# A change to a kernel

A Trainium2 kernel in raw Bass. Each change is traced through the code before it is run; then its result is given, and at the end why.

## The inputs

From the reference program:

~~~python
kernel_name = 'mk_flamingo_gated_d1_seqx_r4_4a680b'
~~~

The reference program's inputs, by name, type and shape:

~~~text
x: float32 [16, 256, 256]
ctx_1024: float32 [16, 256, 256]
g_xattn: float32 [1]
g_ffn: float32 [1]
L0_xattn_Wq: float32 [256, 256]
L0_xattn_bq: float32 [256]
L0_xattn_Wk: float32 [256, 256]
L0_xattn_bk: float32 [256]
L0_xattn_Wv: float32 [256, 256]
L0_xattn_bv: float32 [256]
L0_xattn_Wo: float32 [256, 256]
L0_xattn_bo: float32 [256]
L0_ffn_w_gate: float32 [768, 256]
L0_ffn_w_up: float32 [768, 256]
L0_ffn_w_down: float32 [256, 768]
~~~

## The kernel

This version passes the check below. Parts that the changes do not touch are left out, as marked.

~~~python
from contextlib import ExitStack
import concourse.bass as bass
from concourse import mybir
ALU = mybir.AluOpType
ACT = mybir.ActivationFunctionType
AX = mybir.AxisListType
F32 = mybir.dt.float32
F16 = mybir.dt.float16
I16 = mybir.dt.int16
I32 = mybir.dt.int32
U16 = mybir.dt.uint16
RMAX = bass.bass_isa.ReduceOp.absmax
P = 128
# ... lines 14 to 16 left out
MS = 64.0
HD = 16
NH = 16
PAIRS = NH // 2
QMAX = 32767.0
BLOCK = 32
LEVELS = 65536.0
def attention(nc, t, x, ctx, out):
# ... lines 25 to 34 stand in the diff
    rec_dram = nc.dram_tensor("rec_dram", (2, 4, 4 * S), F32, kind="Internal").ap()
    with ExitStack() as es:
        def sb(name, shape, dt):
            return es.enter_context(nc.sbuf_tensor(name, shape, dt))
        def pb(name, shape, dt):
            return es.enter_context(nc.psum_tensor(name, shape, dt))
        def sem(name):
            return es.enter_context(nc.semaphore(name))
        ident = sb("ident", [P, P], F32)
        wfall = sb("wfall", [P, 3, 2, D], F32)
        wf = {n: wfall[:, i] for i, n in enumerate("qkv")}
        wh = {n: sb("wh_" + n, [P, 2, D], F16) for n in "qkv"}
        wl = {n: sb("wl_" + n, [P, 2, D], F16) for n in "qkv"}
        wof = sb("wof", [P, 2, D], F32)
        woh = sb("woh", [P, 2, D], F16)
        wol = sb("wol", [P, 2, D], F16)
# ... lines 51 to 54 left out
        bo = sb("bo", [P, D], F32)
        tbo = sb("tbo", [P, D], F32)
# ... lines 57 to 61 left out
        xt = sb("xt", [P, 3, KT, D], F32)
        ct = sb("ct", [P, 2, 2, S], F32)
        xn = sb("xn", [P, KT, D], F32)
# ... lines 65 to 68 left out
        xh = sb("xh", [P, 2, S], F16)
        xl = sb("xl", [P, 2, S], F16)
        ch = sb("ch", [P, 2, S], F16)
        cl = sb("cl", [P, 2, S], F16)
        qk = sb("qk", [P, 4, 2, S], F16)
        kst = sb("kst", [97, 3, PAIRS, S], F16)
        qst = sb("qst", [97, 3, 2, PAIRS, S], F16)
# ... lines 76 to 79 left out
        ot = sb("ot", [P, 2, 2, 2, S], F32)
        den = sb("den", [P, 32], F32)
        rec = sb("rec", [P, 32], F32)
        recb = sb("recb", [P, 2, S], F32)
        at = sb("at", [P, 2, 2, S], F32)
        ah = sb("ah", [P, 2, S], F16)
        al = sb("al", [P, 2, S], F16)
        xr = sb("xr", [P, 2, KT, D], F32)
        xb = sb("xb", [P, KT, D], F32)
        y = sb("y", [P, KT, D], F32)
# ... lines 90 to 93 left out
        lmaxs = sb("lmaxs", [P, NB], F32)
        lmax = sb("lmax", [P, 1], F32)
        F = t["w_gate"].shape[0]
        NW = F * D // P
# ... lines 98 to 109 left out
        misc = [pb(f"misc{i}", [P, 2, S], F32) for i in range(2)]
        ident_set = sem("ident_set")
        vt_set = sem("vt_set")
        ones_set = sem("ones_set")
# ... lines 114 to 124 left out
        bias_scaled = sem("bias_scaled")
        gate_done = sem("gate_done")
        gate_scaled = sem("gate_scaled")
# ... lines 128 to 147 left out
        xn_ready = sem("xn_ready")
        xt_done = sem("xt_done")
        xh_done = sem("xh_done")
        xl_done = sem("xl_done")
        ch_done = sem("ch_done")
        cl_done = sem("cl_done")
        q_done = sem("q_done")
        qh_done = sem("qh_done")
        ql_done = sem("ql_done")
        k_done = sem("k_done")
        kh_done = sem("kh_done")
        kl_done = sem("kl_done")
        v_done = sem("v_done")
        v_taken = sem("v_taken")
        stack_loaded = [sem(f"stack_loaded{i}") for i in range(2)]
# ... lines 163 to 165 left out
        top_done = [sem(f"top_done{i}") for i in range(2)]
# ... lines 167 to 171 left out
        den_loaded = sem("den_loaded")
        rec_done = sem("rec_done")
        rec_written = sem("rec_written")
        rec_loaded = sem("rec_loaded")
        packed = [sem(f"packed{i}") for i in range(2)]
        at_done = sem("at_done")
        ah_done = sem("ah_done")
        al_done = sem("al_done")
        xr_loaded = [sem(f"xr_loaded{i}") for i in range(2)]
        xb_done = sem("xb_done")
        o_done = sem("o_done")
        y_done = sem("y_done")
        y_stored = sem("y_stored")
        stats2_done = sem("stats2_done")
        mv2_done = sem("mv2_done")
        ve2_done = sem("ve2_done")
        rstd2_done = sem("rstd2_done")
        ln_done = sem("ln_done")
# ... lines 190 to 208 stand in the diff
            def load_x(b):
                if b >= 3:
                    sp.wait_ge(xn_ready, b - 2)
                sp.dma_start(xt[:, b % 3], xv[b]).then_inc(x_loaded[b % 3], 16)
            def load_c(b):
                if b >= 2:
                    sp.wait_ge(cl_done, b - 1)
                    sp.wait_ge(ch_done, b - 1)
                sp.dma_start(ct[:, b % 2], cv[b]).then_inc(c_loaded[b % 2], 16)
            def load_weights(i):
                name, cols = (("w_gate", D), ("w_up", D), ("w_down", F))[i]
                sp.dma_start(wn[i].rearrange("p (f d) -> p f d", d=cols),
                             t[name].rearrange("(f p) d -> p f d", p=P)).then_inc(wn_loaded[i], 16)
            def stack_q(b):
                n = b % 3
                sp.wait_ge(ql_done, b + 1)
                if b >= 3:
                    sp.wait_ge(st_done, UNITS * (b - 2))
                sp.wait_ge(qst_zeroed, min(b + 1, 3))
                for r in range(2):
                    for d, i in enumerate((0, 0, 1)):
                        lo = 32 * d + r
                        sp.dma_start(qst[lo:lo + 31:2, n, r].rearrange("p j q -> p (j q)"),
                                     qk[r:P:2, i].rearrange("p h q -> p (h q)")).then_inc(stack_loaded[b % 2], 16)
            def stack_k(b):
                n = b % 3
                sp.wait_ge(kl_done, b + 1)
                for d, i in enumerate((2, 3, 2)):
                    sp.dma_start(kst[32 * d:32 * d + 32, n].rearrange("p j q -> p (j q)"),
                                 qk[:, i].rearrange("p h q -> p (h q)")).then_inc(stack_loaded[b % 2], 16)
            def load_tops(b, hf):
                sp.wait_ge(top_done[hf], b + 1)
                for r in range(2):
                    sp.dma_start(qst[96:97, b % 3, r, QA * hf:QA * hf + QA, :], mrow[QA * r:QA * r + QA, hf, :]
                                 ).then_inc(top_loaded[hf], 16)
            load_x(0)
            for n in "qkv":
                sp.dma_start(wf[n], t["w" + n].rearrange("(t p) e -> p t e", p=P)).then_inc(w_loaded, 16)
            load_c(0)
            load_x(1)
            sp.dma_start(bqk[:, 0, :], t["bq"]).then_inc(b_loaded, 16)
            sp.dma_start(bqk[:, 1, :], t["bk"]).then_inc(b_loaded, 16)
            load_c(1)
            load_weights(0)
            sp.dma_start(gx[:], t["gx"].rearrange("(o d) -> o d", o=1).broadcast_to((P, 1))).then_inc(g_loaded, 16)
            sp.dma_start(gf[:], t["gf"].rearrange("(o d) -> o d", o=1).broadcast_to((P, 1))).then_inc(g_loaded, 16)
            sp.dma_start(bo[:], t["bo"].rearrange("(o d) -> o d", o=1).broadcast_to((P, D))).then_inc(bo_loaded, 16)
# ... lines 256 to 265 stand in the diff
                    sp.wait_ge(ot_taken, 2 * b + 2)
# ... lines 267 to 273 stand in the diff
                    if b >= 2:
                        sp.wait_ge(at_done, b - 1)
# ... lines 276 to 282 stand in the diff
                    sp.dma_start(recb[:].rearrange("p u q -> p (u q)"),
                                 rec_dram[b % 2].rearrange("c (v o w) -> (c v) o w", v=2, o=1).broadcast_to((8, HD, 2 * S))
                                 ).then_inc(rec_loaded, 16)
# ... lines 286 to 300 stand in the diff
                if g == PREP[2] - 20:
                    sp.wait_ge(w_low, 1)
                    load_weights(2)
            sp.wait_ge(y_stored, 16 * NB)
        @block.tensor
        def _(pe):
            def split_product(o, lh, ll, rh, rl):
# ... lines 308 to 322 left out
            def turn_weights(i, k):
# ... lines 324 to 329 left out
                for f in range(6):
                    if i < 2:
                        at0 = f * D + half_ * P
# ... lines 333 to 336 left out
            def values(b, u):
# ... lines 338 to 340 left out
                if u == 0:
                    pe.wait_ge(v_taken, b + 1)
# ... lines 343 to 350 left out
            for g in STEPS:
                it, j = divmod(g, PAIRS)
                if 0 <= it + 1 < NB:
                    b = it + 1
                    if j == 0:
                        pe.wait_ge(stack_loaded[b % 2], 144 * (b // 2 + 1))
                    for tt in range(KT):
# ... lines 358 to 360 left out
                        for r in range(2):
                            mm = nc.tensor.matmul(s_ps[tt][:, r, :], qst[0:96, b % 3, r, j, tt * P:(tt + 1) * P],
                                                  kst[0:96, b % 3, j, :], start=True, stop=True)
                        mm.then_inc(s_done, 1)
                if 0 <= it < NB:
                    b = it
                    if g == 0:
                        pe.wait_ge(ones_set, 1)
# ... lines 369 to 373 left out
                    for kt in range(KT):
# ... lines 375 to 377 left out
                        nc.tensor.matmul(st_ps[u % 3][:], kst[:, b % 3, j, kt * P:(kt + 1) * P],
                                         qst[:, b % 3, :, j, :], start=True, stop=True).then_inc(st_done, 1)
                if (b := batch(g, V)) is not None:
                    pe.wait_ge(kl_done, before(g, K))
                    pe.wait_ge(v_taken, b)
                    pe.wait_ge(cl_done, b + 1)
                    pe.wait_ge(weights_low, 3)
                    to = bank(g)
                    for tt in range(KT):
                        mm = split_product(to[:, tt, :], lambda k: ch[:, k, tt * P:(tt + 1) * P],
# ... lines 388 to 394 stand in the diff
                    pe.wait_ge(wo_low, 1)
                    to = bank(g)
                    for tt in range(KT):
                        mm = split_product(to[:, tt, :], lambda k: ah[:, k, tt * P:(tt + 1) * P],
                                           lambda k: al[:, k, tt * P:(tt + 1) * P],
                                           lambda k: woh[:, k, :], lambda k: wol[:, k, :])
                    mm.then_inc(o_done, 1)
                if (b := batch(g, Q)) is not None:
                    pe.wait_ge(y_done, before(g, PROJ))
                    pe.wait_ge(ql_done, b)
                    pe.wait_ge(xl_done, b + 1)
                    pe.wait_ge(weights_low, 3)
                    project(bank(g), "q", xh, xl, q_done)
                if (b := batch(g, K)) is not None:
                    pe.wait_ge(top_done[0], before(g, TOP0))
                    pe.wait_ge(kl_done, b)
                    pe.wait_ge(cl_done, b + 1)
                    project(bank(g), "k", ch, cl, k_done)
                if g == -12:
                    pe.wait_ge(bv_spread, 1)
                    pe.wait_ge(wo_loaded, 32)
                    for u in range(2):
                        mm = nc.tensor.matmul(pv_ps[:, 0, :], bvw[:, u, :], wof[:, u, :], start=u == 0, stop=u == 1)
                    mm.then_inc(bvo_done, 1)
                if (b := batch(g, 2)) is not None:
                    if b == 0:
                        pe.wait_ge(gate_scaled, 2)
                        pe.wait_ge(vt_set, 2)
                    values(b, 0)
                if (b := batch(g, 4)) is not None:
                    values(b, 1)
                if (b := batch(g, 6)) is not None:
                    values(b, 2)
                if (b := batch(g, 8)) is not None:
                    values(b, 3)
                if (b := batch(g, TURN)) is not None:
                    pe.wait_ge(top_done[1], before(g, TOP1))
                    pe.wait_ge(xl_done, b)
                    pe.wait_ge(xn_ready, b + 1)
                    to = bank(g)
                    for d in range(2):
                        for tt in range(KT):
                            mm = nc.tensor.transpose(to[:, d, tt * P:(tt + 1) * P], xn[:, tt, d * P:(d + 1) * P], ident[:])
                    mm.then_inc(xt_done, 1)
                if (b := batch(g, TOP0)) is not None:
                    pe.wait_ge(xl_done, before(g, TURN))
                    pe.wait_ge(max_done, UNITS * b + UNITS // 2)
                    turn_tops(b, 0, bank(g))
                if (b := batch(g, TOP1)) is not None:
                    pe.wait_ge(ql_done, before(g, Q))
                    pe.wait_ge(max_done, UNITS * b + UNITS)
                    turn_tops(b, 1, bank(g))
                for i in range(3):
                    if g in (PREP[i] + 5, PREP[i] + 6):
                        if i == 0:
                            pe.wait_ge(ident16_set, 1)
                        else:
                            pe.wait_ge(max_done, UNITS * NB)
                        for k in range(2):
                            turn_weights(i, 2 * (g - PREP[i] - 5) + k)
        @block.scalar
        def _(act):
            def high(i, frm, done):
                for e in range(2):
                    op = nc.scalar.activation(qk[:, 2 * i, e, :], frm[:, e, :], ACT.Identity, bias=bqk_s[:, i, e:e + 1])
                op.then_inc(done, 1)
            def take(b, v):
                act.wait_ge(pv_done, 4 * b + 2 * v + 2)
                if b >= 2:
                    act.wait_ge(at_done, b - 1)
                nc.scalar.copy(ot[:, b % 2, v], pv_ps[:]).then_inc(ot_taken, 1)
            def tops(b, hf):
                act.wait_ge(top_turned[hf], b + 1)
                if b:
                    act.wait_ge(top_loaded[hf], 32 * b)
                frm = bank(PAIRS * b + (TOP0, TOP1)[hf])
                nc.scalar.activation(mrow[:, hf, :], frm[0:8, 0, :], ACT.Copy, scale=1.0 / MS).then_inc(top_done[hf], 1)
            def keep_weights(i, k):
                act.wait_ge(w_turned, 4 * i + k + 1)
                part, half_ = k // 2, k % 2
                frm = (s_ps if i else st_ps)[k % 2][:].rearrange("p a b -> p (a b)").bitcast(F16)[:, 0:F]
                if i < 2:
                    dst = t[("wgt", "wut")[i]][:, part, half_]
                else:
                    dst = t["wdt"][:, part, 3 * half_:3 * half_ + 3].rearrange("p f d -> p (f d)")
                nc.scalar.copy(dst, frm).then_inc(w_kept, 1)
            act.wait_ge(w_loaded, 48)
            for n in "qkv":
# ... lines 483 to 488 stand in the diff
                        act.wait_ge(pv_done, 4 * b + j // 2 - 1)
                    for kt in range(KT):
                        u = UNITS * b + KT * j + kt
# ... lines 492 to 505 stand in the diff
                    act.wait_ge(vt_set, 2)
# ... lines 507 to 531 stand in the diff
                if g == -13:
                    act.wait_ge(g_loaded, 32)
                    nc.scalar.activation(tg[:], gx[:], ACT.Tanh).then_inc(gate_done, 1)
                    nc.scalar.activation(t["tgf"][:], gf[:], ACT.Tanh).then_inc(gate_done, 1)
                    act.wait_ge(wo_loaded, 32)
                    nc.scalar.activation(woh[:], wof[:], ACT.Copy, scale=WS).then_inc(wo_high, 1)
                for i in range(3):
                    if g == PREP[i] + 3:
# ... lines 540 to 542 left out
                        nc.scalar.copy(wq[:, i % 2, 0], wn[i]).then_inc(w_high, 1)
                    if g in (PREP[i] + 5, PREP[i] + 6):
                        for k in range(2):
                            keep_weights(i, 2 * (g - PREP[i] - 5) + k)
        @block.vector
        def _(dve):
            def normal_stats(b):
                dve.wait_ge(x_loaded[b % 3], 16 * (b // 3 + 1))
                for tt in range(KT):
                    nc.vector.bn_stats(stats[:, tt, :], xt[:, b % 3, tt, :]).then_inc(stats_done, 1)
                if b:
                    dve.wait_ge(xn_ready, b)
                dve.wait_ge(stats_done, KT * (b + 1))
                for tt in range(KT):
                    nc.vector.bn_aggr(mv[:, tt, :], stats[:, tt, :]).then_inc(mv_done, 1)
            def blocks(a):
                return a.rearrange("p (k w) -> p k w", w=BLOCK)
            def wide(a):
                return a[:].rearrange("p (k o) -> p k o", o=1).broadcast_to((P, NBLK, BLOCK))
            def block_scales(i):
# ... lines 563 to 565 left out
                nc.vector.tensor_scalar(bs[:], bm[:], 1.0 / 7.0, 1e-12, ALU.mult, ALU.max).then_inc(blk_scaled, 1)
                dve.wait_ge(blk_scaled, 2 * i + 1)
                nc.vector.reciprocal(bi[:], bs[:]).then_inc(blk_inv, 1)
                nc.vector.tensor_scalar(bf[:], bs[:], FS, None, ALU.mult).then_inc(blk_scaled, 1)
            def to_integers(i):
                dve.wait_ge(blk_inv, i + 1)
                nc.vector.tensor_tensor(blocks(wi[:]), blocks(wn[i]), wide(bi), ALU.mult).then_inc(w_int, 1)
                dve.wait_ge(w_int, i + 1)
                nc.vector.tensor_scalar(wi[:], wi[:], 7.0, -8.0, ALU.min, ALU.max).then_inc(w_clipped, 1)
            def from_integers(i):
                dve.wait_ge(w_clipped, i + 1)
                dve.wait_ge(blk_scaled, 2 * i + 2)
                nc.vector.tensor_tensor(blocks(wn[i]), blocks(wi[:]), wide(bf), ALU.mult).then_inc(w_real, 1)
            def low_weights(i):
                dve.wait_ge(w_high, i + 1)
                nc.vector.tensor_tensor(wq[:, i % 2, 1], wn[i], wq[:, i % 2, 0], ALU.subtract).then_inc(w_low, 1)
            def low(i, frm, done):
                for e in range(2):
                    op = nc.vector.scalar_tensor_tensor(out=qk[:, 2 * i + 1, e, :], in0=frm[:, e, :],
                                                        scalar=bqk_s[:, i, e:e + 1], in1=qk[:, 2 * i, e, :],
                                                        op0=ALU.add, op1=ALU.subtract)
                op.then_inc(done, 1)
            nc.vector.memset(half[:], -0.5).then_inc(half_set, 1)
            nc.vector.memset(qst[:, 1].rearrange("p r j q -> p (r j q)").bitcast(I32), 0).then_inc(qst_zeroed, 1)
            normal_stats(0)
            dve.wait_ge(rstd_done, 1)
            for tt in range(KT):
                op = nc.vector.tensor_scalar(xn[:, tt, :], xt[:, 0, tt, :], mv[:, tt, 0:1], rstd[:, tt:tt + 1],
                                             ALU.subtract, ALU.mult)
            op.then_inc(xn_ready, 1)
            nc.vector.memset(qst[:, 2].rearrange("p r j q -> p (r j q)").bitcast(I32), 0).then_inc(qst_zeroed, 1)
            for n, m in zip("qkv", range(3)):
                dve.wait_ge(weights_high, m + 1)
                nc.vector.scalar_tensor_tensor(out=wl[n][:], in0=wf[n][:], scalar=WS, in1=wh[n][:],
                                               op0=ALU.mult, op1=ALU.subtract).then_inc(weights_low, 1)
            dve.wait_ge(b_loaded, 32)
            nc.vector.tensor_scalar(bqk_s[:], bqk[:], WS, None, ALU.mult).then_inc(bias_scaled, 1)
            dve.wait_ge(bias_scaled, 1)
            for g in STEPS:
                it, j = divmod(g, PAIRS)
                if 0 <= it + 1 < NB:
                    b = it + 1
                    for tt in range(KT):
                        dve.wait_ge(s_done, UNITS * b + KT * j + tt + 1)
# ... lines 610 to 660 stand in the diff
                                          ).then_inc(bv_spread, 1)
                    dve.wait_ge(ident_set, 2)
                    nc.vector.tensor_copy(t["ident16"][:], ident[:]).then_inc(ident16_set, 1)
                if g == -10:
                    dve.wait_ge(gate_done, 1)
                    nc.vector.tensor_scalar(tgs[:], tg[:], 1.0 / WS, None, ALU.mult).then_inc(gate_scaled, 1)
                    dve.wait_ge(bvo_done, 1)
                    dve.wait_ge(bo_loaded, 16)
                    nc.vector.tensor_tensor(tbo[:], pv_ps[:, 0, :], bo[:], ALU.add).then_inc(gate_scaled, 1)
                    dve.wait_ge(gate_scaled, 2)
                    nc.vector.tensor_scalar(tbo[:], tbo[:], tg[:, 0:1], None, ALU.mult).then_inc(gate_scaled, 1)
                    dve.wait_ge(wo_high, 1)
                    nc.vector.scalar_tensor_tensor(out=wol[:], in0=wof[:], scalar=WS, in1=woh[:], op0=ALU.mult,
                                                   op1=ALU.subtract).then_inc(wo_low, 1)
                for i in range(3):
                    if g == PREP[i]:
                        block_scales(i)
                    if g == PREP[i] + 1:
                        to_integers(i)
                    if g == PREP[i] + 2:
                        from_integers(i)
                    if g == PREP[i] + 4:
                        low_weights(i)
            dve.wait_ge(lnmax_done, NB)
            nc.vector.tensor_reduce(lmax[:], lmaxs[:], AX.X, ALU.max).then_inc(lmax_done, 1)
        @block.gpsimd
        def _(pool):
            def root(var, eps_out, out_, first, second, b):
                nc.gpsimd.tensor_scalar(eps_out[:], var, EPS, 1.0, ALU.add, ALU.mult).then_inc(first, 1)
                pool.wait_ge(first, b + 1)
                nc.gpsimd.tensor_tensor(out_[:], eps_out[:], half[:], ALU.pow).then_inc(second, 1)
            def normalise(b):
                pool.wait_ge(mv_done, KT * (b + 1))
                root(mv[:, :, 1], ve, rstd, ve_done, rstd_done, b)
                if b:
                    pool.wait_ge(rstd_done, b + 1)
                    pool.wait_ge(xt_done, b)
                    for tt in range(KT):
                        op = nc.gpsimd.tensor_scalar(xn[:, tt, :], xt[:, b % 3, tt, :], mv[:, tt, 0:1],
                                                     rstd[:, tt:tt + 1], ALU.subtract, ALU.mult)
                    op.then_inc(xn_ready, 1)
            nc.gpsimd.memset(ident[:], 0.0).then_inc(ident_set, 1)
            pool.wait_ge(ident_set, 1)
            nc.gpsimd.affine_select(out=ident[:], in_=ident[:], compare_op=ALU.not_equal, fill=1.0, base=0,
                                    pattern=[[-1, P]], channel_multiplier=1).then_inc(ident_set, 1)
            nc.gpsimd.memset(qst[:, 0].rearrange("p r j q -> p (r j q)").bitcast(I32), 0).then_inc(qst_zeroed, 1)
            pool.wait_ge(half_set, 1)
            normalise(0)
# ... lines 709 to 723 stand in the diff
                        pool.wait_ge(rstd2_done, b + 1)
# ... lines 725 to 747 stand in the diff
def feed_forward(nc, t, out):
    NB, S, D = out.shape
    F = t["w_gate"].shape[0]
    KT = S // P
    DT = D // P
    FT = F // P
    CB = 2
    CW = CB * S
    NC = NB // CB
    PR = FT // 2
    ov = out.rearrange("b (p t) d -> b p t d", t=KT)
    with ExitStack() as es:
# ... lines 760 to 770 left out
        ps = es.enter_context(nc.psum_tensor("pairs", [P, 4, 2, CW], F32))
        xi = h3[:].rearrange("p d f w -> p (d f w)")[:, 0:2 * CB * KT * D].bitcast(I16).rearrange(
# ... lines 773 to 829 left out
        def _(pe):
            def turn(c, d):
                pe.wait_ge(x_int, c + 1)
                bank = ps[:, 3, d].bitcast(F16)
                for e in range(DT):
                    for k in range(CB * KT):
                        mm = nc.tensor.transpose(bank[:, e * CW + k * P:e * CW + (k + 1) * P],
# ... lines 837 to 868 left out
            def down(c, d):
                for b in range(CB):
                    pe.wait_ge(h3_done, CB * c + b + 1)
                    pe.wait_ge(z_done, CB * c + b + 1)
                    for tt in range(KT):
                        tok = (b * KT + tt) * P
                        terms = [(l, h, f) for l, h in ((0, 0), (0, 1), (1, 0)) for f in range(FT)]
                        for n, (l, h, f) in enumerate(terms):
# ... lines 877 to 882 left out
                            mm = nc.tensor.matmul(ps[:, 2 + d, b, tt * D:(tt + 1) * D], lh, wdt[:, h, f, :],
# ... lines 884 to 888 left out
        def _(act):
            act.sem_inc(g_kept, PR)
            act.sem_inc(qu_done, PR)
            def high(c, d):
                act.wait_ge(xt_turned, c + 1)
                nc.scalar.copy(xq[:, 0, c], ps[:, 3, d].bitcast(I16).rearrange("p (e w) -> p e w", e=DT)
                               ).then_inc(xt_high, 1)
            high(0, 0)
            def keep(c, d):
                if ahead(c, 1):
                    high(c + 1, 1 - d)
                for p in range(PR):
                    act.wait_ge(g_done, held(act, PR * c + p + 1))
                    nc.scalar.copy(gb[:, c, 2 * p:2 * p + 2, :], ps[:, p]).then_inc(g_kept, 1)
# ... lines 903 to 940 left out
            def last(c, d):
                for b in range(CB):
# ... lines 943 to 947 left out
                    nc.scalar.copy(h3[:, d, :, tok], ib[:, d, :, tok]).then_inc(h3_done, 1)
            rounds(nc.scalar, 0, NC - 1, last)
        @block.vector
        def _(dve):
# ... lines 952 to 956 left out
            def scale(m, unit, imm, s, k):
                linked(nc.vector.tensor_scalar(col(TMP), m, unit, imm / QMAX, ALU.mult, ALU.mult))
                linked(nc.vector.tensor_scalar(col(s), col(TMP), 1e-12, None, ALU.max))
                linked(nc.vector.reciprocal(col(TMP), col(s)))
                linked(nc.vector.tensor_scalar(col(k), col(TMP), unit, imm, ALU.mult, ALU.mult))
# ... lines 962 to 966 left out
            linked(nc.vector.tensor_scalar(col(SX), t["lmaxall"][:], 1.0 / QMAX, 1e-12, ALU.mult, ALU.max))
            linked(nc.vector.reciprocal(col(KX), col(SX)))
            def integers(c, d):
                nc.vector.tensor_scalar(xi[:, d].rearrange("p b t e -> p b (t e)"), words[:, bass.ds(CB * c, CB)],
                                        col(KX), None, ALU.mult).then_inc(x_int, 1)
            def low(c, d):
                dve.wait_ge(xt_high, c + 1)
                nc.vector.tensor_tensor(xq[:, 1, c], ps[:, 3, d].bitcast(I16).rearrange("p (e w) -> p e w", e=DT),
                                        xq[:, 0, c], ALU.subtract).then_inc(xt_low, 1)
# ... lines 976 to 979 left out
            low(0, 0)
            dve.wait_ge(xt_turned, 1)
            integers(2, 0)
            def gate_max(c, d):
                if ahead(c, 1):
                    low(c + 1, 1 - d)
# ... lines 986 to 1001 left out
            def gated(c, d):
                dve.wait_ge(sq_done, c + 1)
                for p in range(PR + 1):
                    if p < PR:
                        nc.vector.tensor_tensor(gb[:, c, 2 * p:2 * p + 2], ia[:, d, 2 * p:2 * p + 2],
                                                ib[:, d, 2 * p:2 * p + 2].bitcast(U16), ALU.mult).then_inc(p2_done, 1)
# ... lines 1008 to 1027 left out
            def products(c, d):
                for p in range(PR + 1):
                    if p < PR:
                        dve.wait_ge(q2_done, PR * c + p + 1)
                        dve.wait_ge(qu_done, PR * c + p + 1 + PR)
                        nc.vector.tensor_tensor(gb[:, c, 2 * p:2 * p + 2], ia[:, d, 2 * p:2 * p + 2],
                                                ib[:, d, 2 * p:2 * p + 2], ALU.mult).then_inc(p3_done, 1)
# ... lines 1035 to 1041 left out
            nc.vector.tensor_tensor(col(KD), col(S2), col(SU), ALU.mult).then_inc(p3_max, 1)
# ... lines 1043 to 1045 left out
            linked(nc.vector.tensor_scalar(col(KD), col(S3), t["tgf"][:, 0:1], 1.0 / FS, ALU.mult, ALU.mult))
            def last_low(c, d):
                for b in range(CB):
# ... lines 1049 to 1051 left out
                    nc.vector.tensor_tensor(ia[:, d, :, tok].bitcast(F16), ib[:, d, :, tok], h3[:, d, :, tok],
                                            ALU.subtract).then_inc(l3_done, 1)
            def residual(c, d):
                for b in range(CB):
                    dve.wait_ge(y_loaded[d], 8 * (c - d) + 16)
                    dve.wait_ge(d_done, CB * c + b + 1 + 2 * CB)
                    nc.vector.scalar_tensor_tensor(out=yb[:, d, b, :], in0=ps[:, 2 + d, b, :], scalar=col(KD),
                                                   in1=yb[:, d, b, :], op0=ALU.mult, op1=ALU.add).then_inc(z_done, 1)
# ... lines 1060 to 1068 left out
        def _(pool):
# ... lines 1070 to 1074 left out
            def body(c, d):
                pool.wait_ge(z_stored[d], held(pool, 8 * CB * (c - d) + 16))
                pool.dma_start(yb[:, d], ov[bass.ds(CB * c, CB)].rearrange("b p t d -> p b (t d)")
# ... lines 1078 to 1080 left out
        def _(sp):
            def body(c, d):
                for b in range(CB):
                    sp.wait_ge(z_done, held(sp, CB * c + b + 1 + 2 * CB))
                    sp.dma_start(ov[CB * c + b], yb[:, d, b].rearrange("p (t d) -> p t d", t=KT)
# ... lines 1086 to 1089 left out
            for d in range(2):
                sp.wait_ge(z_stored[d], held(sp, 16 * NB // 2 + 16))
def build(nc, a, out):
    NB, S, D = out.shape
    F = a["w_gate"].shape[0]
    with ExitStack() as es:
        def sb(name, shape, dt):
            a[name] = es.enter_context(nc.sbuf_tensor(name, shape, dt))
        sb("lnall", [P, NB, S // P * D], F32)
# ... lines 1099 to 1101 left out
        sb("wgt", [P, 2, D // P, F], F16)
        sb("wut", [P, 2, D // P, F], F16)
        sb("wdt", [P, 2, F // P, D], F16)
# ... lines 1105 to 1135 left out
~~~

## The check

Each version is built for the chip and then run in the instruction-level simulator with its race detector on. The run must end, and the outputs must be finite and agree with the reference within bounds. A version can fail by a data race, a semaphore race, a deadlock, NaN or inf, wrong values, a read of memory that it has not written, or a refusal by the build. The simulator fills memory that was never written with NaN and refuses most reads of bytes that still belong to an earlier tile. The race detector takes semaphore waits and drains, with what follows from them, as order. Queue order serves between TensorE's matmuls and transposes, except in the row-tile case below; on another engine it does not order a compute instruction's write after an earlier compute instruction's read, whatever the distance. It also counts as data races, when nothing orders them, two engines on one PSUM bank and 32-partition quadrant, reads included; two matmuls from different row tiles of one tiling mode into one bank and quadrant; and two Pool instructions in which different Q7 cores both read or both write the same 16 partitions, the cores being counted from each operand's start partition. A wait on an engine's compute instruction covers its earlier compute instructions. Most reads of SBUF or PSUM bytes last written under another tensor's name are refused, padding included.

## Change 1, to the kernel above

~~~diff
--- before.py
+++ after.py
@@ -25,10 +25,11 @@
     NB, S, D = x.shape
     KT = S // P
     UNITS = PAIRS * KT
-    STEPS = range(-44, PAIRS * NB + 34)
+    STEPS = range(-40, PAIRS * NB + 31)
     QA = 4
-    TURN, Q, K, V, TOP0, TOP1, PROJ = -22, -19, -17, -15, -4, 0, 27
-    PREP = (-15, PAIRS * (NB - 1), PAIRS * (NB - 1) + 5)
+    ONES = 0x54005400
+    TURN, Q, K, V, TOP0, TOP1, PROJ = -18, -15, -13, -11, -4, 0, 23
+    PREP = (-8, PAIRS * (NB - 1), PAIRS * (NB - 1) + 5)
     xv = x.rearrange("b (p t) d -> b p t d", t=KT)
     cv = ctx.rearrange("b (k p) s -> b p k s", p=P)
     ov = out.rearrange("b (p t) d -> b p t d", t=KT)
@@ -190,19 +191,13 @@
         lnmax_done = sem("lnmax_done")
         lmax_done = sem("lmax_done")
         all_done = sem("all_done")
-        def late(b):
-            return -6 if b >= NB - 2 else 0
         def batch(g, off):
             b, rest = divmod(g - off, PAIRS)
             return b if rest == 0 and 0 <= b < NB else None
-        def ending(g, off):
-            for b in range(NB):
-                if g == PAIRS * b + off + late(b):
-                    return b
         def before(g, off):
             return min(max(-(-(g - off) // PAIRS), 0), NB)
         def bank(g):
-            return misc[(7 * (g // PAIRS) + (0, 1, 2, 3, 4, 5, 5, 6)[g % PAIRS]) % 2]
+            return misc[(7 * (g // PAIRS) + (0, 1, 1, 2, 3, 4, 5, 6)[g % PAIRS]) % 2]
         block = es.enter_context(nc.Block())
         @block.sync
         def _(sp):
@@ -256,10 +251,11 @@
             sp.dma_start(wof[:], t["wo"]).then_inc(wo_loaded, 16)
             sp.dma_start(bvc[:], t["bv"]).then_inc(wo_loaded, 16)
             for g in STEPS:
-                if (b := batch(g, -32)) is not None and b >= 2:
-                    load_c(b)
-                if (b := batch(g, -15)) is not None:
-                    stack_k(b)
+                if (b := batch(g, -40)) is not None and b >= 2:
+                    load_x(b)
+                if (b := batch(g, 24)) is not None:
+                    sp.wait_ge(y_done, b + 1)
+                    sp.dma_start(ov[b], y[:]).then_inc(y_stored, 16)
                 if (b := batch(g, 1)) is not None:
                     load_tops(b, 1)
                 if (b := batch(g, 10)) is not None:
@@ -267,7 +263,15 @@
                     if b:
                         sp.wait_ge(rec_done, b)
                     sp.dma_start(den[:], ot[HD:P:32, b % 2].rearrange("p v u q -> p (v u q)")).then_inc(den_loaded, 16)
-                if (b := batch(g, 11)) is not None:
+                if (b := batch(g, -13)) is not None:
+                    stack_q(b)
+                if (b := batch(g, -28)) is not None and b >= 2:
+                    load_c(b)
+                if (b := batch(g, -11)) is not None:
+                    stack_k(b)
+                if (b := batch(g, -3)) is not None:
+                    load_tops(b, 0)
+                if (b := batch(g, 14)) is not None:
                     sp.wait_ge(rec_done, b + 1)
                     sp.dma_start(rec_dram[b % 2].rearrange("c (g w) -> (c g) w", w=32), rec[:]).then_inc(rec_written, 16)
                     sp.wait_ge(den_loaded, 16 * (b + 1))
@@ -276,7 +280,6 @@
                     for c in range(4):
                         sp.dma_start(ot[32 * c + HD:32 * c + 32, b % 2, 0], ot[32 * c:32 * c + HD, b % 2, 1]
                                      ).then_inc(packed[b % 2], 16)
-                if (b := batch(g, 12)) is not None:
                     sp.wait_ge(rec_written, 16 * (b + 1))
                     if b:
                         sp.wait_ge(at_done, b)
@@ -286,15 +289,6 @@
                     if b >= 2:
                         sp.wait_ge(xb_done, b - 1)
                     sp.dma_start(xr[:, b % 2], xv[b]).then_inc(xr_loaded[b % 2], 16)
-                if (b := batch(g, -44)) is not None and b >= 2:
-                    load_x(b)
-                if (b := ending(g, 28)) is not None:
-                    sp.wait_ge(y_done, b + 1)
-                    sp.dma_start(ov[b], y[:]).then_inc(y_stored, 16)
-                if (b := batch(g, -3)) is not None:
-                    load_tops(b, 0)
-                if (b := batch(g, -17)) is not None:
-                    stack_q(b)
                 if g == PREP[1] - 20:
                     sp.wait_ge(weights_low, 3)
                     load_weights(1)
@@ -388,7 +382,7 @@
                                            lambda k: cl[:, k, tt * P:(tt + 1) * P],
                                            lambda k: wh["v"][:, k, :], lambda k: wl["v"][:, k, :])
                     mm.then_inc(v_done, 1)
-                if (b := ending(g, PROJ)) is not None:
+                if (b := batch(g, PROJ)) is not None:
                     pe.wait_ge(v_taken, before(g, V))
                     pe.wait_ge(y_done, b)
                     pe.wait_ge(al_done, b + 1)
@@ -483,6 +477,23 @@
                 nc.scalar.activation(wh[n][:], wf[n][:], ACT.Copy, scale=WS).then_inc(weights_high, 1)
             for g in STEPS:
                 it, j = divmod(g, PAIRS)
+                if (b := batch(g, -3)) is not None:
+                    tops(b, 0)
+                if (b := batch(g, 1)) is not None:
+                    tops(b, 1)
+                if (b := batch(g, -14)) is not None:
+                    act.wait_ge(q_done, b + 1)
+                    if b:
+                        act.wait_ge(stack_loaded[(b - 1) % 2], 144 * ((b - 1) // 2 + 1))
+                    act.wait_ge(bias_scaled, 1)
+                    high(0, bank(PAIRS * b + Q), qh_done)
+                if (b := batch(g, -12)) is not None:
+                    act.wait_ge(k_done, b + 1)
+                    high(1, bank(PAIRS * b + K), kh_done)
+                if (b := batch(g, -17)) is not None:
+                    act.wait_ge(xt_done, b + 1)
+                    act.wait_ge(q_done, b)
+                    nc.scalar.copy(xh[:], bank(PAIRS * b + TURN)[:]).then_inc(xh_done, 1)
                 if 0 <= it < NB:
                     b = it
                     if j % 2 == 0 and 4 * b + j // 2 >= 2:
@@ -492,14 +503,11 @@
                         act.wait_ge(st_done, u + 1)
                         nc.scalar.activation(pt[:, (j // 2) % 2, j % 2, kt], st_ps[u % 3][:], ACT.Exp,
                                              scale=1.0 / (WS * WS * HD ** 0.5)).then_inc(exp_done, 1)
-                if (b := batch(g, -16)) is not None:
-                    act.wait_ge(k_done, b + 1)
-                    high(1, bank(PAIRS * b + K), kh_done)
-                if (b := batch(g, 1)) is not None:
-                    tops(b, 1)
+                if (b := batch(g, 5)) is not None:
+                    take(b, 0)
                 if (b := batch(g, 9)) is not None:
                     take(b, 1)
-                if (b := batch(g, -14)) is not None:
+                if (b := batch(g, -10)) is not None:
                     act.wait_ge(v_done, b + 1)
                     if b >= 3:
                         act.wait_ge(pv_done, 4 * (b - 2))
@@ -507,25 +515,11 @@
                     frm = bank(PAIRS * b + V)
                     nc.scalar.activation(vt[:, b % 3, :, :, 0:HD], frm[:].rearrange("p t (h j) -> p t h j", j=HD),
                                          ACT.Copy, scale=1.0 / WS).then_inc(v_taken, 1)
-                if (b := batch(g, -21)) is not None:
-                    act.wait_ge(xt_done, b + 1)
-                    act.wait_ge(q_done, b)
-                    nc.scalar.copy(xh[:], bank(PAIRS * b + TURN)[:]).then_inc(xh_done, 1)
-                if (b := batch(g, -20)) is not None:
+                if (b := batch(g, -16)) is not None:
                     act.wait_ge(c_loaded[b % 2], 16 * (b // 2 + 1))
                     act.wait_ge(v_done, b)
                     nc.scalar.copy(ch[:], ct[:, b % 2]).then_inc(ch_done, 1)
-                if (b := batch(g, 5)) is not None:
-                    take(b, 0)
-                if (b := batch(g, -3)) is not None:
-                    tops(b, 0)
-                if (b := batch(g, -18)) is not None:
-                    act.wait_ge(q_done, b + 1)
-                    if b:
-                        act.wait_ge(stack_loaded[(b - 1) % 2], 144 * ((b - 1) // 2 + 1))
-                    act.wait_ge(bias_scaled, 1)
-                    high(0, bank(PAIRS * b + Q), qh_done)
-                if (b := ending(g, 23)) is not None:
+                if (b := batch(g, 20)) is not None:
                     act.wait_ge(at_done, b + 1)
                     act.wait_ge(o_done, b)
                     nc.scalar.copy(ah[:], at[:, b % 2]).then_inc(ah_done, 1)
@@ -610,51 +604,51 @@
                         lo = 8 * (j // QA) + j % QA
                         nc.vector.tensor_reduce(negm[:, b % 2, tt, lo:lo + 5:4], s_ps[tt][:], AX.X, ALU.max, negate=True
                                                 ).then_inc(max_done, 1)
-                if (b := batch(g, -16)) is not None:
-                    dve.wait_ge(kh_done, b + 1)
-                    low(1, bank(PAIRS * b + K), kl_done)
-                if (b := ending(g, 25)) is not None:
-                    dve.wait_ge(ah_done, b + 1)
-                    dve.wait_ge(o_done, b)
-                    nc.vector.tensor_tensor(al[:], at[:, b % 2], ah[:], ALU.subtract).then_inc(al_done, 1)
-                if (b := batch(g, 11)) is not None:
-                    dve.wait_ge(den_loaded, 16 * (b + 1))
-                    if b:
-                        dve.wait_ge(rec_written, 16 * b)
-                    nc.vector.reciprocal(rec[:], den[:]).then_inc(rec_done, 1)
-                if (b := batch(g, -21)) is not None:
-                    dve.wait_ge(xh_done, b + 1)
-                    nc.vector.tensor_tensor(xl[:], bank(PAIRS * b + TURN)[:], xh[:], ALU.subtract).then_inc(xl_done, 1)
-                if (b := ending(g, 28)) is not None:
+                if (b := batch(g, 24)) is not None:
                     dve.wait_ge(o_done, b + 1)
                     dve.wait_ge(xb_done, b + 1)
                     if b:
                         dve.wait_ge(y_stored, 16 * b)
                         dve.wait_ge(ln_done, KT * b)
-                    frm = bank(PAIRS * b + PROJ + late(b))
+                    frm = bank(PAIRS * b + PROJ)
                     nc.vector.scalar_tensor_tensor(out=y[:], in0=frm[:], scalar=tgs[:, 0:1], in1=xb[:],
                                                    op0=ALU.mult, op1=ALU.add).then_inc(y_done, 1)
-                if (b := ending(g, 29)) is not None:
+                if (b := batch(g, 25)) is not None:
                     dve.wait_ge(y_done, b + 1)
                     for tt in range(KT):
                         nc.vector.bn_stats(stats2[:, tt, :], y[:, tt, :]).then_inc(stats2_done, 1)
                     dve.wait_ge(stats2_done, KT * (b + 1))
                     for tt in range(KT):
                         nc.vector.bn_aggr(mv2[:, tt, :], stats2[:, tt, :]).then_inc(mv2_done, 1)
-                if (b := ending(g, 30)) is not None and b >= NB - 2:
+                if (b := batch(g, -14)) is not None:
+                    dve.wait_ge(qh_done, b + 1)
+                    low(0, bank(PAIRS * b + Q), ql_done)
+                if (b := batch(g, 26)) is not None and b >= NB - 2:
                     dve.wait_ge(rstd2_done, b + 1)
                     for tt in range(KT):
                         nc.vector.tensor_scalar(t["lnall"][:, b, tt * D:(tt + 1) * D], y[:, tt, :], mv2[:, tt, 0:1],
                                                 rstd2[:, tt:tt + 1], ALU.subtract, ALU.mult).then_inc(ln_done, 1)
-                if (b := ending(g, 34)) is not None:
+                if (b := batch(g, -29)) is not None and b:
+                    normal_stats(b)
+                if (b := batch(g, -12)) is not None:
+                    dve.wait_ge(kh_done, b + 1)
+                    low(1, bank(PAIRS * b + K), kl_done)
+                if (b := batch(g, 12)) is not None:
+                    dve.wait_ge(den_loaded, 16 * (b + 1))
+                    if b:
+                        dve.wait_ge(rec_written, 16 * b)
+                    nc.vector.reciprocal(rec[:], den[:]).then_inc(rec_done, 1)
+                if (b := batch(g, 21)) is not None:
+                    dve.wait_ge(ah_done, b + 1)
+                    dve.wait_ge(o_done, b)
+                    nc.vector.tensor_tensor(al[:], at[:, b % 2], ah[:], ALU.subtract).then_inc(al_done, 1)
+                if (b := batch(g, 30)) is not None:
                     dve.wait_ge(ln_done, KT * (b + 1))
                     nc.vector.tensor_reduce(lmaxs[:, b:b + 1], t["lnall"][:, b, :], AX.X, ALU.max,
                                             apply_absolute_value=True).then_inc(lnmax_done, 1)
-                if (b := batch(g, -18)) is not None:
-                    dve.wait_ge(qh_done, b + 1)
-                    low(0, bank(PAIRS * b + Q), ql_done)
-                if (b := batch(g, -33)) is not None and b:
-                    normal_stats(b)
+                if (b := batch(g, -17)) is not None:
+                    dve.wait_ge(xh_done, b + 1)
+                    nc.vector.tensor_tensor(xl[:], bank(PAIRS * b + TURN)[:], xh[:], ALU.subtract).then_inc(xl_done, 1)
                 if g == -14:
                     dve.wait_ge(wo_loaded, 32)
                     nc.vector.tensor_copy(bvw[:], bvc[:].rearrange("p (u o) -> p u o", o=1).broadcast_to((P, 2, P))
@@ -709,15 +703,22 @@
             nc.gpsimd.memset(vt[:, :, :, :, HD:32], 0.0).then_inc(vt_set, 1)
             pool.wait_ge(vt_set, 1)
             nc.gpsimd.memset(vt[:, :, :, :, HD:HD + 1], 1.0).then_inc(vt_set, 1)
+            pool.wait_ge(vt_set, 2)
+            nc.gpsimd.memset(kst[96:97].rearrange("p n j q -> p (n j q)").bitcast(I32), ONES).then_inc(ones_set, 1)
+            pool.wait_ge(ones_set, 1)
             for g in STEPS:
-                if (b := ending(g, 26)) is not None:
-                    if b == 0:
-                        pool.wait_ge(gate_scaled, 3)
-                    pool.wait_ge(xr_loaded[b % 2], 16 * (b // 2 + 1))
-                    pool.wait_ge(y_done, b)
-                    nc.gpsimd.tensor_tensor(xb[:], xr[:, b % 2], tbo[:].rearrange("p (o d) -> p o d", o=1).broadcast_to((P, KT, D)),
-                                            ALU.add).then_inc(xb_done, 1)
-                if (b := ending(g, 30)) is not None:
+                if (b := batch(g, -15)) is not None:
+                    pool.wait_ge(ch_done, b + 1)
+                    if b:
+                        pool.wait_ge(v_done, b)
+                    nc.gpsimd.tensor_tensor(cl[:], ct[:, b % 2], ch[:], ALU.subtract).then_inc(cl_done, 1)
+                if (b := batch(g, 18)) is not None:
+                    pool.wait_ge(rec_loaded, 16 * (b + 1))
+                    pool.wait_ge(packed[b % 2], 64 * (b // 2 + 1))
+                    if b >= 2:
+                        pool.wait_ge(al_done, b - 1)
+                    nc.gpsimd.tensor_tensor(at[:, b % 2], ot[:, b % 2, 0], recb[:], ALU.mult).then_inc(at_done, 1)
+                if (b := batch(g, 26)) is not None:
                     pool.wait_ge(mv2_done, KT * (b + 1))
                     root(mv2[:, :, 1], ve2, rstd2, ve2_done, rstd2_done, b)
                     if b < NB - 2:
@@ -725,23 +726,15 @@
                         for tt in range(KT):
                             nc.gpsimd.tensor_scalar(t["lnall"][:, b, tt * D:(tt + 1) * D], y[:, tt, :], mv2[:, tt, 0:1],
                                                     rstd2[:, tt:tt + 1], ALU.subtract, ALU.mult).then_inc(ln_done, 1)
-                if (b := batch(g, -29)) is not None and b:
+                if (b := batch(g, -28)) is not None and b:
                     normalise(b)
-                if (b := batch(g, -19)) is not None:
-                    pool.wait_ge(ch_done, b + 1)
-                    if b:
-                        pool.wait_ge(v_done, b)
-                    nc.gpsimd.tensor_tensor(cl[:], ct[:, b % 2], ch[:], ALU.subtract).then_inc(cl_done, 1)
-                if (b := batch(g, 16)) is not None:
-                    pool.wait_ge(rec_loaded, 16 * (b + 1))
-                    pool.wait_ge(packed[b % 2], 64 * (b // 2 + 1))
-                    if b >= 2:
-                        pool.wait_ge(al_done, b - 1)
-                    nc.gpsimd.tensor_tensor(at[:, b % 2], ot[:, b % 2, 0], recb[:], ALU.mult).then_inc(at_done, 1)
-                if g == -11:
-                    pool.wait_ge(cl_done, 2)
-                    nc.gpsimd.memset(kst[96:97], MS).then_inc(ones_set, 1)
-                    pool.wait_ge(ones_set, 1)
+                if (b := batch(g, 22)) is not None:
+                    if b == 0:
+                        pool.wait_ge(gate_scaled, 3)
+                    pool.wait_ge(xr_loaded[b % 2], 16 * (b // 2 + 1))
+                    pool.wait_ge(y_done, b)
+                    nc.gpsimd.tensor_tensor(xb[:], xr[:, b % 2], tbo[:].rearrange("p (o d) -> p o d", o=1).broadcast_to((P, KT, D)),
+                                            ALU.add).then_inc(xb_done, 1)
             pool.wait_ge(lmax_done, 1)
             nc.gpsimd.partition_all_reduce(t["lmaxall"][:], lmax[:], P, RMAX).then_inc(all_done, 1)
             pool.wait_ge(all_done, 1)
~~~

### Trace

1. The hunks, in order.
   - Constants: `STEPS` is -40 to 8*NB+30. TURN, Q, K, V, PROJ become -18, -15, -13, -11, 23, and TOP0 and TOP1 stay at -4 and 0. `PREP[0]` is -8, and `ONES` is new.
   - `late`/`ending` go, and `bank` gets a new tuple for `misc[0..1]`.
   - Sync: loads, stacks, `rec` and `y` transfers move, and the offset-12 block joins the offset-14 one.
   - Tensor: PROJ uses `batch`; its other waits are unchanged.
   - Scalar: `tops`, `high`, `xh` go before the exps; `ch`, `vt`, `ah` move.
   - Vector: `y`, `stats2`, `ql`, `kl`, `rec`, `al`, `xl` move.
   - Pool: `kst[96:97]` is filled early through an I32 view; `cl`, `at`, `xb`, `normalise` and the second norm move.

2. New memset: `kst[96:97]...bitcast(I32), ONES`. Each half is 0x5400: exponent field 21, so 2^6 = 64.0, equal to `MS`. The 32-bit value has set bits only from 10 to 30, 21 significant bits, so it is exact even through fp32. It starts at partition 96, and `pool.wait_ge(vt_set, 2)` orders it after the previous memset. `stack_k` writes partitions 0-95 only. `pe.wait_ge(ones_set, 1)` at g = 0 covers the reader. This holds.

3. Bank numbering. The remainders mod 8 are TOP1 0, Q 1, K 3, TOP0 4, V 5, TURN 6, PROJ 7. The tuple (0,1,1,2,3,4,5,6) gives the indices 0, 1, 2, 3, 4, 5, 6, with 7 per period. Where no slot of the period is missing, producers therefore alternate strictly between the two `misc` tiles. Each one must be ordered after the readers of the producer two places before it.

4. Does a cycle of waits arise? Batch 0: TURN at -18 needs `xn_ready` 1 from before the loop. `xh`/`xl` come at -17, Q at -15, `ch` at -16, `cl` on Pool at -15, K at -13, V at -11. Pool's `normalise(1)` at -20 waits for `xt_done` 1, which comes from TURN 0 at -18 and needs nothing later on Pool. `normalise(2)` at -12 waits for TURN 1 at -10; V 0 at -11 lies before that and of Pool's semaphores waits only for `cl_done` 1, already issued. Middle trip: `normalise` at 8m+4 waits for TURN at 8m+6, while V at 8m+5 needs the `cl` of 8m+1. No cycle.

5. The output tail: `den` at +10, reciprocal at +12, Sync at +14, `at` at +18, `ah` at +20, `al` at +21, `xb` at +22, PROJ at +23, `y` and its store at +24, statistics at +25, root and norm at +26, maximum at +30. The last g used is 8*NB+22, inside the range. `take` for b >= 2 waits for `at_done` b-1, made at 8b+2, before 8b+5. The merged Sync block waits for `at_done` b, made at 8b+10. Forward progress holds.

6. Now the reuse waits, which the diff did not touch. V waits for `kl_done, before(g, K)`: two before V (4) is K (2), a match. PROJ (6) waits for `v_taken`, a match. Q (1) waits for `y_done` of PROJ, a match. K (2) follows TOP1 (0) but waits for `top_done[0]`. TOP0 (3) follows Q (1) but waits for `xl_done`. TURN (5) follows TOP0 (3) but waits for `top_done[1]`. TOP1 (0) follows TURN (5) but waits for `ql_done`. In the old order TOP1, V, TURN, PROJ, TOP0, Q, K these four waits matched, so each needs another cover now.

7. Is TOP0 covered? At g = -4, b = 0, it waits for `max_done` 8, which the maxima of steps -8 to -5 supply. DVE issued `low(0, ...)` of Q batch 1 at -6, before the maximum of -5, and that op waited for `qh_done` 2. A wait on a DVE instruction covers its earlier ones, so Q's readers are behind it. Closed by `pe.wait_ge(max_done, UNITS * b + UNITS // 2)`.

8. Is K covered? K at 8m+3 overwrites the bank of TOP1 at 8m, read by `tops(b, 1)` at 8m+1 ahead of that step's exps. Any PE wait on an exp of step 8m+1 or later would cover it. The `st_ps` ring has three slots; its exact waits are in omitted lines, so this is only plausible.

9. TURN after TOP0 at the start. TOP0 batch 0 at g = -4: 7*(-1)+3 = -4, `misc[0]`. TURN batch 2 at g = -2: 7*(-1)+5 = -2, `misc[0]`. Between them ACT reads `frm[0:8, 0, :]` in `tops(0, 0)` at g = -3. TURN's waits are `top_done[1]` >= before(-2, 0) = 0, `xl_done` >= 2 (made at -9) and `xn_ready` >= 3 (Pool, -12). V batch 1 at -3 waits for `kl_done` 2, whose ACT partner is at -4. No exp exists for g < 0. None of the printed waits follows `tops(0, 0)`; it needs three batches.

10. TOP1 after TURN. TOP1 batch 0 at g = 0 uses index 0, `misc[0]`, the same as TURN batch 2. DVE reads it in `nc.vector.tensor_tensor(xl[:], bank(PAIRS * b + TURN)[:], ...)` at g = -1, issued last in that step, after the step's maxima. TOP1 waits for `max_done` 16, met by the maximum before the `xl` op, and `ql_done` >= before(0, -15) = 2, made at -6. Neither follows `xl_done` 3. Could the exp waits help? ACT does not wait for `xl_done` before them. The next PE wait for `xl_done` 3 is Q at g = 1, too late. The middle trip g = 8 repeats it: TURN 3 at 6, `xl` at the end of step 7, TOP1 at 8 with `max_done` 32 and `ql_done` 3 (made at 2).

11. Which conflict is it? TURN fills partitions 0-127; the `xl` read spans them. `turn_tops` writes the part read as `frm[0:8, 0, :]`, the same bank and quadrant. The Trainium skill's PSUM page states that two engines on one bank and quadrant at once raise a collision, and asks for a semaphore guard by bank and quadrant. Here PE's write is unordered after DVE's read.

12. Weighing: waits progress, the constant is right, and the step ranges fit. The unguarded `misc` reuse of steps 9 and 10 does not depend on timing for the detector, and recurs each period. The omitted lines (`turn_tops`, the score waits) could only save it with an `xl_done` or `top_done[0]` wait, for which the old order had no use. The forecast is a data race on a `misc` PSUM bank between TensorE and its readers.

Verdict before the run: it fails with a data race (chance of passing: 6 in 100).

### Result

The version failed with a data race.

~~~text
PsumBankConflict: PSUM bank conflict (core 0): PE WRITE(misc0) and the earlier Activation READ(misc0) both use PSUM bank 6, partitions 0-31, and nothing orders them: the earlier instruction is Activation instruction #21 and engine PE is only synchronized with Activation instructions through #20.
Prior Instruction I-4086 : ACT Activation wait:S[top_turned0]>=1 out=[dt.float16@mrow_set:[[512, 8], [1, 256]]] in=[dt.float32@misc0_set:[[512, 8], [1, 256]], 0, 0.015625, 0] func=ActivationFunctionType.Copy  update:S[top_done0]++1
Current Instruction I-904 :  PE Matmult wait:S[xn_ready]>=3 out=[dt.float32@misc0_set:[[512, 128], [1, 128]]] in=[dt.float32@ident_set:[[128, 128], [1, 128]], dt.float32@xn_set:[[512, 128], [1, 128]]] start_tensor_calc=True stop_tensor_calc=True is_transpose=True tile_size=(128, 128) tile_position=(0, 0) 
~~~

## Trying a fix

Step 9 found this fault: the PE transpose waiting `xn_ready` >= 3 is TURN batch 2, and Activation instruction #21, reading `misc0`, is `tops(0, 0)`. The repair must rotate all four stale waits of step 6 to the producer two places back, since step 10 has its own conflict.

~~~diff
--- before.py
+++ after.py
@@ -401,5 +401,5 @@
                     project(bank(g), "q", xh, xl, q_done)
                 if (b := batch(g, K)) is not None:
-                    pe.wait_ge(top_done[0], before(g, TOP0))
+                    pe.wait_ge(top_done[1], before(g, TOP1))
                     pe.wait_ge(kl_done, b)
                     pe.wait_ge(cl_done, b + 1)
@@ -423,5 +423,5 @@
                     values(b, 3)
                 if (b := batch(g, TURN)) is not None:
-                    pe.wait_ge(top_done[1], before(g, TOP1))
+                    pe.wait_ge(top_done[0], before(g, TOP0))
                     pe.wait_ge(xl_done, b)
                     pe.wait_ge(xn_ready, b + 1)
@@ -432,9 +432,9 @@
                     mm.then_inc(xt_done, 1)
                 if (b := batch(g, TOP0)) is not None:
-                    pe.wait_ge(xl_done, before(g, TURN))
+                    pe.wait_ge(ql_done, before(g, Q))
                     pe.wait_ge(max_done, UNITS * b + UNITS // 2)
                     turn_tops(b, 0, bank(g))
                 if (b := batch(g, TOP1)) is not None:
-                    pe.wait_ge(ql_done, before(g, Q))
+                    pe.wait_ge(xl_done, before(g, TURN))
                     pe.wait_ge(max_done, UNITS * b + UNITS)
                     turn_tops(b, 1, bank(g))
~~~

TURN 2 now waits for `top_done[0]` >= 1 and TOP1 0 for `xl_done` >= 3; each reader is issued a step earlier and waits for nothing later on PE, so no cycle arises. Missing slots at the start are covered by `xl_done` and `kl_done`; near the end TOP1 after TOP0 rests on likely exp waits in left-out lines. The main risk is a second fault hidden by the first, such as the moved weight turns reusing `st_ps` shortly before g = 0. A pass is more likely than not. Chance of passing: 77 in 100.

The patched version passed the check.

The run confirms that the reported pair is ordered and that no further fault shows in the simulator; the patched version was not run on a chip. The patch cures the fault and keeps the whole reordering. It gives up the freedom of `TURN` to run before `tops`. In `TOP0`, step 7 had found cover already, so no run shows that hunk to be needed, and the try's "must rotate all four" is too strong. After the last `TURN`, the last two batches of `TOP1` each reuse the bank of `TOP0`; their cover by exp waits is a guess at left-out lines, and `top_done[0]` could be awaited there too.

## Why change 1 failed

The rule is that a TensorE write to a PSUM bank and quadrant must be ordered after another engine's earlier read there. It comes from the check, and the Trainium skill's PSUM page agrees: the two at once raise a collision and can return wrong data. In the old order `TOP1` stood two places before `TURN`, so `top_done[1]` protected the bank. In the new order `TOP0` stands there, while `TURN` still waits for `top_done[1]`, at batch 2 for a count of 0. With no order, the tops could also be overwritten before being copied. A chip is exposed to both. Not run.

The trace in hindsight. Step 9 decided it. The third batch that it needs exists: NB is 16 by the printed shape of `x`.

Step 10's pair comes later and no run reports it. The printed waits do not cover it. In the patched version `TOP1` waits for `xl_done` >= `before(0, -18)` = 3, which orders it.

Step 8 rested on left-out lines and stays open, since the patched version adds `top_done[1]` to K without testing whether it was needed. Step 12's claim that only an `xl_done` or `top_done[0]` wait in the left-out lines could help was false: a wait on a later instruction of the reading engine covers the read too, as steps 7 and 8 use. Its "recurs each period" was shown for `TOP1` only; for `TURN` after g = 0, exp waits may cover the read.

To carry over. When a change reorders the writers that share alternating PSUM tiles, list the new order and check that each writer is ordered, by its own wait or by another that covers it, after every reader of the tile's previous use, evaluating the wait's number at the first trips, where a threshold can be 0, and at the last ones, where a writer can be missing from the order.
